# A change to a kernel

A Trainium2 kernel in raw Bass. Each change is traced through the code before it is run; then its result is given, and at the end why.

## The inputs

From the reference program:

~~~python
kernel_name = 'mk_conv_preact_d4_conv_nchw64_r2_d1e8b8'
~~~

The reference program's inputs, by name, type and shape:

~~~text
x: float32 [32, 32, 32, 32]
L0_conv_Wg: float32 [32, 8]
L0_conv_bg: float32 [8]
L0_conv_Wexp: float32 [8, 32, 32, 3, 3]
L0_conv_bexp: float32 [8, 32]
L1_conv_w_route: float32 [4, 32]
L1_conv_b_route: float32 [4]
L1_conv_w_experts: float32 [4, 32, 32, 3, 3]
L2_conv_codebook: float32 [512, 32]
L3_conv_w_grid: float32 [18, 32]
L3_conv_b_grid: float32 [18]
L3_conv_w_conv: float32 [32, 32, 3, 3]
~~~

## The kernel

This version passes the check below. Parts that the changes do not touch are left out, as marked.

~~~python
from contextlib import ExitStack
import numpy as np
import concourse.bass as bass
from concourse import mybir
ALU = mybir.AluOpType
ACT = mybir.ActivationFunctionType
AX = mybir.AxisListType
F32 = mybir.dt.float32
I32 = mybir.dt.int32
U32 = mybir.dt.uint32
BF16 = mybir.dt.bfloat16
F16 = mybir.dt.float16
B, C, H, W = 32, 32, 32, 32
PIX = H * W
IMG = 4
GROUPS = B // IMG
P = IMG * C
PS = 8
NV = H // PS + 1
# ... lines 20 to 27 stand in the diff
E1 = 4
G1 = W + 2
TAPS = 9
CODES = 512
CCH = CODES // 128
TILES = PIX // 128
CORN = 4
TROWS = 9 * 128
XP3 = TROWS + G1 + 2
ROW = TAPS * CORN * C
TC = TAPS * C
# ... lines 39 to 44 stand in the diff
          "code_iota", "first_rank", "grid"]
def build(nc, A, out):
    ctx = ExitStack()
    with ctx:
        def sb(name, shape, dt=F32):
            return ctx.enter_context(nc.sbuf_tensor(name, shape, dt))
        def bank(name):
            return ctx.enter_context(nc.psum_tensor(name, [128, 512], F32))
        def sem(name):
            return ctx.enter_context(nc.semaphore(name))
        ident = sb("ident_sb", [128, 128])
        pick = sb("pick_sb", [IMG * E0, 2 * IMG, 128])
        sume = sb("sume_sb", [128, C])
        same = sb("same_sb", [128, 128])
        iota = sb("iota_sb", [128, CODES], F16)
        rank = sb("rank_sb", [PATCHES, IMG, E0])
# ... lines 61 to 67 stand in the diff
        broute = sb("broute", [128, E1])
        cb2 = sb("cb2", [128, CODES])
        negone = sb("negone", [C, 1])
        codes = sb("codes", [128, CCH * C])
        codes_b = sb("codes_b", [128, PARTS, CCH * C], BF16)
        wgrid = sb("wgrid", [128, IMG * 2 * TAPS])
        bgrid = sb("bgrid", [128, 2 * TAPS])
        wc = sb("wc", [128, 3, C])
# ... lines 76 to 83 left out
        xp0 = sb("xp0", [128, G0 * G0])
        arena = sb("arena", [128, IMG * PATCHES * CUT])
        xs0 = arena[0:3 * C, :].rearrange("p (i n s) -> p i n s", i=IMG, s=CUT)
        xs3 = arena[:, 0:2 * TROWS].rearrange("p (b n) -> p b n", b=2)
        cells = arena[:, 2 * TROWS:3 * TROWS]
        cbsq = xlast[0:C, 0:CODES]
# ... lines 90 to 95 stand in the diff
        rt_t = sb("rt_t", [IMG * E0, PATCHES])
        rtb = sb("rtb", [128, 2 * IMG, PATCHES])
        ex0 = sb("ex0", [128, IMG, 2, ROWN])
        blocks = sb("blocks", [128, 2 * NV * ROWN])
        win = blocks[:, 0:PATCHES * WROW].rearrange("p (n s) -> p n s", s=WROW)
        yc = blocks[:, 0:NV * ROWN]
        yb = blocks[:, NV * ROWN:2 * NV * ROWN]
        xp1 = sb("xp1", [128, G1 * G1])
        sm1 = sb("sm1", [128, 4, E1])
        mix = sb("mix", [128, TC])
        bd1 = sb("bd1", [128, TAPS, 128])
# ... lines 107 to 109 left out
        onehot_t = sb("onehot_t", [128, 2, CODES], BF16)
        ident_b = sb("ident_b", [128, 128], BF16)
        top = sb("top", [128, 2, 8])
        code = sb("code", [128, 2, 8], U32)
        q2 = sb("q2", [128, PIX])
# ... lines 115 to 127 stand in the diff
        samp_t = sb("samp_t", [128, 3, 128])
        fin = sb("fin", [128, PIX])
        P0, P1, P2, P3, P4, P5, PT, PO = [bank(f"bank{n}") for n in range(8)]
# ... lines 131 to 139 stand in the diff
        x_loaded = sem("x_loaded")
        x3_ready = sem("x3_ready")
# ... lines 142 to 150 stand in the diff
        route_ready = sem("route_ready")
        route_t = sem("route_t")
        route_t_sb = sem("route_t_sb")
        route_b = sem("route_b")
        conv0_done = sem("conv0_done")
        relu_done = sem("relu_done")
# ... lines 157 to 184 left out
        granted = sem("granted")
# ... lines 186 to 193 left out
        pe_passed, dve_passed = sem("pe_passed"), sem("dve_passed")
# ... lines 195 to 203 left out
        def _(sp):
            sp.sem_inc(stored, STORED_AHEAD)
            def load_x(g):
                sp.wait_ge(x3_ready, g)
                sp.dma_start(xres[:], A["x"].rearrange("(g p) n -> g p n", p=P)[bass.ds(g, 1)]
                             .rearrange("g p n -> (g p) n")).then_inc(x_loaded, 16)
            load_x(0)
            for dst, src in (
                (ident[:], A["ident"]), (pick[:], A["pick_expert"]), (sume[:], A["sum_experts"]),
                (same[:], A["same_image"]), (rank[:], A["first_rank"]), (grid[:], A["grid"]),
                (w0[:], A["Wexp"]), (bexp[:], A["bexp"]), (bg[:], A["bg"].partition_broadcast(PATCHES)),
            ):
                sp.dma_start(dst, src).then_inc(loaded, 16)
# ... lines 217 to 224 stand in the diff
                sp.wait_ge(fin_ready, TILES * (IMG * b + i + 1) + AHEAD)
                sp.wait_ge(stored, 16 * (IMG * b + i) + STORED_AHEAD)
                rows = A["out"].rearrange("(n p) m -> n p m", p=C)
                sp.dma_start(rows[bass.ds(IMG * b + i, 1)].rearrange("n p m -> (n p) m"),
                             fin[C * i:C * (i + 1), :]).then_inc(stored, 16)
# ... lines 230 to 235 stand in the diff
                sp.sem_inc(sp_passed, 1)
                sp.dma_start(win_dram.rearrange("i (c n) s -> (i c) (n s)", c=C),
                             win.rearrange("p n s -> p (n s)")).then_inc(win_out, 16)
                sp.wait_ge(win_out, 16 * (g + 1))
                sp.sem_inc(sp_passed, 1)
                sp.wait_ge(tabled[IMG - 1], 16 * g)
# ... lines 242 to 250 stand in the diff
                sp.wait_ge(y_in, 16 * g)
                for i in range(IMG):
                    sp.dma_start(y_dram[i].rearrange("(p c) s -> c p s", c=C),
                                 yc[C * i:C * (i + 1), :].rearrange("c (p s) -> c p s", s=PS * PS)
                                 ).then_inc(y_out, 16)
                sp.wait_ge(y_out, 16 * IMG * (g + 1))
                sp.dma_start(yb[:], y_dram.rearrange("i (c n) s -> (i c) (n s)", c=C)).then_inc(y_in, 16)
                store(b, 1)
                def shift(i):
                    if i >= 2:
                        sp.wait_ge(cells_t, IMG * g + i - 1)
                    for q in range(CORN):
                        f = (q // 2) * G1 + q % 2
                        sp.dma_start(xs3[C * q:C * (q + 1), i % 2, :],
                                     xp3[C * i:C * (i + 1), f:f + TROWS]).then_inc(xs3_loaded[i % 2], 16)
                def write_table(i):
                    sp.wait_ge(cells_sb, 3 * (IMG * g + i + 1))
                    sp.sem_inc(sp_passed, 1)
                    if not isinstance(g, int):
                        sp.wait_ge(samp_ready, TILES * (IMG * (g - 1) + i + 1))
                        sp.sem_inc(sp_passed, 1)
                    sp.dma_start(table[i].rearrange("(n p) c -> p n c", p=128),
                                 cells.rearrange("p (n c) -> p n c", c=128)).then_inc(tabled[i], 16)
                sp.wait_ge(xn3_ready, g + 1)
# ... lines 275 to 283 left out
            schedule(sp, front, store)
            sp.wait_ge(stored, 16 * B + STORED_AHEAD)
        @block.gpsimd
        def _(pool):
            def seen(n):
                pool.wait_ge(gathered[n % 2], 16 * TAPS * (TILES * IMG // 2 * g + n // 2 + 1))
                pool.sem_inc(tile_ready, 1)
            with pool.Fori(0, GROUPS) as g:
                for i in range(IMG):
                    pool.wait_ge(tabled[i], 16 * (g + 1))
                    for t in range(TILES):
                        n = TILES * i + t
                        pool.wait_ge(granted, IMG * TILES * g + n + 1)
                        pool.sem_inc(pool_passed, 1)
# ... lines 298 to 304 stand in the diff
                seen(IMG * TILES - 1)
        @block.scalar
# ... lines 307 to 323 stand in the diff
            def root(g, n):
                act.wait_ge(var_ready, 4 * g + n + 1)
                act.activation(sd[:], ve[:], ACT.Sqrt).then_inc(sd_ready, 1)
# ... lines 327 to 337 stand in the diff
                        act.wait_ge(conv0_done, 2 * n + h + 1)
                        act.activation(ex0[:, i, h, :], PP[2 * (i % 2) + h][:, 0:ROWN], ACT.Relu,
                                       bias=bexp[:, h:h + 1]).then_inc(relu_done, 1)
                def sums(v):
                    act.wait_ge(sum0_done, NV * g + v + 1 + AHEAD)
                    act.copy(yc[:, bass.ds(v * ROWN, ROWN)], P4[:, 0:ROWN]).then_inc(yc_done, 1)
                def row(v, i, t):
                    relu(v, 0)
                    relu(v, 1)
                    tiles(b, i, t, t + 1)
                    relu(v, 2)
                    tiles(b, i, t + 1, t + 2)
                    relu(v, 3)
                row(0, 0, 6)
                act.wait_ge(win_out, 16 * (g + 1))
                with act.Fori(1, NV) as v:
# ... lines 354 to 364 stand in the diff
                    n = IMG * (TILES * g + t) + i
                    act.wait_ge(score_done, n - 3 + AHEAD)
                    act.copy(xs2[0:C, i, :], xn2[C * i:C * (i + 1), bass.ds(128 * t, 128)]
                             ).then_inc(staged2, 1)
# ... lines 369 to 373 left out
                def codes_out(t):
                    act.wait_ge(q_done, IMG * (TILES * g + t + 1) + AHEAD)
                    act.copy(qx[:, bass.ds(t, 1), :].rearrange("p a c -> p (a c)"), P4[:, 0:128]).then_inc(qx_ready, 1)
# ... lines 377 to 383 left out
                for i in range(IMG):
                    stage(0, i)
                body(0, True, False)
                with act.Fori(1, TILES - 1) as t:
# ... lines 388 to 394 stand in the diff
                         xp3[:, 0:G1 * G1].rearrange("p (h w) -> p h w", w=G1)[:, 1:H + 1, 1:W + 1]
                         ).then_inc(flat3_ready, 1)
                def cells_copy(i):
                    for b in range(3):
# ... lines 399 to 408 left out
                tiles(b, 3, 0, 3)
                cells_copy(2)
                tiles(b, 3, 3, 6)
                cells_copy(3)
                tiles(b, 3, 6, 8)
# ... lines 414 to 419 left out
            def tiles(b, i, first, end):
                if b is not None:
                    for t in range(end - first if isinstance(first, int) else 1):
                        copy_samples(b, i, first + t)
# ... lines 424 to 428 left out
        def _(dve):
            def norm(g, n, src, dst):
                for h in range(2):
                    dve.bn_stats(stats[:, h, :], src[:, h * 512:(h + 1) * 512])
# ... lines 433 to 435 left out
                dve.tensor_scalar(ve[:], mv[:, 1:2], EPS, None, ALU.add).then_inc(var_ready, 1)
# ... lines 437 to 439 left out
                dve.tensor_tensor(nr[:, 1:2], ve[:], nr[:, 0:1], ALU.mult)
                dve.drain()
                dve.tensor_scalar(nr[:, 2:3], nr[:, 1:2], sd[:], 0.5, ALU.add, ALU.mult)
                dve.drain()
                dve.reciprocal(nr[:, 3:4], nr[:, 2:3])
                dve.drain()
                return dve.tensor_scalar(dst, src if len(dst.shape) == 2 else src.rearrange("p (h w) -> p h w", w=W),
# ... lines 447 to 452 stand in the diff
            dve.sem_inc(zeroed, 1)
            def prepare():
                for t in (xp1[:], xp3[:], bd1[:], xs2[:], cb2[C:2 * C, :], cb2[2 * C:, :]):
                    dve.memset(t, 0.0)
# ... lines 457 to 465 stand in the diff
                    if k < PARTS - 1:
                        dve.tensor_tensor(codes_rest, codes[:] if k == 0 else codes_rest, codes_b[:, k, :],
                                          ALU.subtract)
                        dve.drain()
                dve.tensor_tensor(cbsq, cb2[0:C, :], cb2[0:C, :], ALU.mult).then_inc(sq_ready, 1)
                dve.wait_ge(norms_ready, 1)
                dve.tensor_copy(cb2[C:C + 1, :], P0[C:C + 1, :])
                dve.tensor_scalar(cb2[0:C, :], cb2[0:C, :], 2.0, None, ALU.mult)
            def front(g, b):
                clear(b, 0)
                tiles(b, 0, 0, 1)
                dve.wait_ge(x_loaded, 16 * (g + 1))
# ... lines 478 to 503 stand in the diff
                dve.drain()
                dve.tensor_reduce(mx[:, 0], lg[:, 0], AX.X, ALU.max)
                dve.drain()
                def per_image(t):
                    return t.unsqueeze(2).broadcast_to([PATCHES, IMG, E0])
                dve.tensor_tensor(lg[:, 1], lg[:, 0], per_image(mx[:, 0]), ALU.subtract).then_inc(diff_ready, 1)
                dve.tensor_tensor(lg[:, 3], lg[:, 0], per_image(mx[:, 0]), ALU.is_equal)
                dve.drain()
                dve.tensor_tensor(lg[:, 3], lg[:, 3], rank[:], ALU.mult)
# ... lines 513 to 517 left out
                dve.tensor_reduce(mx[:, 2], lg[:, 2], AX.X, ALU.add)
                dve.drain()
                dve.reciprocal(mx[:, 1], mx[:, 2])
                dve.drain()
                dve.tensor_tensor(lg[:, 5], lg[:, 4], per_image(mx[:, 1]), ALU.mult).then_inc(route_ready, 1)
                dve.wait_ge(route_t, g + 1)
                dve.tensor_copy(rt_t[:], P0[0:IMG * E0, 64:64 + PATCHES]).then_inc(route_t_sb, 1)
# ... lines 525 to 530 stand in the diff
                    dve.wait_ge(relu_done, 2 * (n + 1) + AHEAD)
                    e = ex0[:, i].rearrange("p h (n s) -> p h n s", s=PS * PS)
                    r = rtb[:, 2 * i:2 * i + 2, bass.ds(NV * v, NV)].unsqueeze(3)
                    dve.tensor_tensor(e, e, r.broadcast_to([128, 2, NV, PS * PS]), ALU.mult).then_inc(gated, 1)
# ... lines 535 to 541 left out
                    gate(v, 3)
                    residual(b, i, t + 1)
                row(0, 0, 6)
                clear(b, 1)
# ... lines 546 to 552 stand in the diff
                    y = yb[:, ROWN * v:ROWN * v + PS * PS * (W // PS)].rearrange("p (h r q) -> p r h q", r=PS, q=PS)
                    dve.tensor_tensor(x, x, y, ALU.add)
                dve.drain()
                grid1 = xp1[:].rearrange("p (h w) -> p h w", w=G1)[:, 1:H + 1, 1:W + 1]
                norm(g, 1, xres[:], grid1)
                dve.drain()
                dve.tensor_reduce(sm1[:, 0, 0:1], grid1, AX.XY, ALU.add)
                dve.drain()
                dve.tensor_scalar(sm1[:, 3, :], wroute[:], sm1[:, 0, 0:1], 1.0 / PIX, ALU.mult, ALU.mult
                                  ).then_inc(pooled, 1)
                dve.wait_ge(rlog_ready, g + 1)
                dve.tensor_tensor(sm1[:, 1, :], P0[:, 0:E1], broute[:], ALU.add).then_inc(z_ready, 1)
                dve.wait_ge(ez_ready, g + 1)
                dve.tensor_scalar(sm1[:, 2, :], sm1[:, 2, :], 1.0, None, ALU.add)
# ... lines 567 to 569 left out
                dve.tensor_scalar(mix[:], wmix[:, 0, :], sm1[:, 0, 0:1], None, ALU.mult)
                for e in range(1, E1):
                    dve.drain()
                    dve.scalar_tensor_tensor(out=mix[:], in0=wmix[:, e, :], scalar=sm1[:, 0, e:e + 1], in1=mix[:],
                                             op0=ALU.mult, op1=ALU.add)
                dve.drain()
# ... lines 576 to 582 stand in the diff
                    dve.tensor_tensor(x, x, PP[1 + h][:, :], ALU.add).then_inc(x2_ready, 1)
                dve.drain()
                dve.wait_ge(off_done, g)
                norm(g, 2, xres[:], xn2[:]).then_inc(xn2_ready, 1)
                def pair_of_units(t, i):
                    n = IMG * (TILES * g + t) + i
                    for j in range(2):
                        dve.wait_ge(score_done, n + j + 1 + AHEAD)
                        dve.sem_inc(dve_passed, 1)
# ... lines 592 to 596 left out
                    for j in range(2):
                        dve.wait_ge(turned, n + j - 1 + AHEAD)
                        dve.tensor_scalar(onehot[:, j, :], iota[:], code[:, j, 0:1], None, ALU.is_equal
                                          ).then_inc(onehot_ready, 1)
# ... lines 601 to 607 stand in the diff
                    dve.tensor_tensor(q2[:, c], PP[h][:, :], xn2[:, c], ALU.subtract)
                dve.tensor_copy(xlast[P - C:P, :], xfin[P - C:P, :]) if not isinstance(g, int) else None
                dve.drain()
                dve.tensor_tensor(q2[:], q2[:], xn2[:], ALU.add)
                dve.drain()
                dve.tensor_tensor(xfin[:], xres[:], q2[:], ALU.add).then_inc(x3_ready, 1)
                dve.drain()
                dve.wait_ge(xs3_loaded[1], 16 * CORN * IMG // 2 * g)
                norm(g, 3, xfin[:], xp3[:, 0:G1 * G1].rearrange("p (h w) -> p h w", w=G1)[:, 1:H + 1, 1:W + 1]
                     ).then_inc(xn3_ready, 1)
                dve.wait_ge(off_done, g + 1)
                ht = TILES // 2
                for h in range(2):
                    for a in range(2):
# ... lines 622 to 656 stand in the diff
                far = pos[:].rearrange("p a i n -> p a (i n)")
                for q in range(CORN):
                    wy = (far if q // 2 else over)[:, 1]
                    wx = (far if q % 2 else over)[:, 0]
# ... lines 661 to 674 stand in the diff
                    dve.sem_inc(dve_passed, 1)
            def residual(b, i, t):
                if b is None:
                    return
                dve.wait_ge(conv3_done, TILES * (IMG * b + i) + t + 1 + AHEAD)
                src = xlast if i == IMG - 1 and not isinstance(b, int) else xfin
                r = slice(C * i, C * (i + 1))
                dve.tensor_tensor(fin[r, bass.ds(128 * t, 128)], src[r, bass.ds(128 * t, 128)], PO[r, 0:128],
                                  ALU.add).then_inc(fin_ready, 1)
            def samples(b, i, t):
                if b is None:
                    return
# ... lines 687 to 700 stand in the diff
            def tiles(b, i, first, end):
                for t in range(first, end):
                    samples(b, i, t)
                    if t > first:
                        residual(b, i, t - 1)
                residual(b, i, end - 1)
# ... lines 707 to 715 left out
        def _(pe):
            pe.sem_inc(sum0_done, AHEAD)
            pe.sem_inc(score_done, AHEAD)
            pe.sem_inc(q_done, AHEAD)
# ... lines 720 to 739 stand in the diff
                             ident[0:PATCHES, 0:PATCHES]).then_inc(route_t, 1)
                pe.wait_ge(route_t_sb, g + 1)
                pe.wait_ge(cells_sb, 3 * IMG * g)
# ... lines 743 to 748 stand in the diff
                    n = IMG * (NV * g + v) + i
# ... lines 750 to 756 stand in the diff
                        m.then_inc(conv0_done, 1)
                def add_up(v):
                    pe.wait_ge(gated, IMG * (NV * g + v + 1))
                    pe.wait_ge(yc_done, NV * g + v + AHEAD)
# ... lines 761 to 765 left out
                def row(v, i, t):
                    conv(v, 0)
                    if not isinstance(v, int):
                        add_up(v - 1)
                    conv(v, 1)
                    turn_samples(b, i, t)
                    conv(v, 2)
                    convolve(b, i, t)
                    turn_samples(b, i, t + 1)
                    conv(v, 3)
                    convolve(b, i, t + 1)
                row(0, 0, 6)
# ... lines 778 to 784 stand in the diff
                grid1 = xp1[:].rearrange("p (h w) -> p h w", w=G1)
                for h in range(2):
                    for k in range(TAPS):
                        y = H // 2 * h + k // 3
                        m = pe.matmul(PP[1 + h][:, :], bd1[:, k, :], grid1[:, y:y + H // 2, k % 3:k % 3 + W],
# ... lines 790 to 801 stand in the diff
                    pe.wait_ge(staged2, n + 1)
                    pe.wait_ge(onehot_ready, n - 3 + AHEAD)
                    pe.matmul(SCORES[i][:, :], xs2[:, i, :], cb2[:], start=True, stop=True).then_inc(score_done, 1)
                def turn(t, i):
# ... lines 806 to 835 left out
                        turn(TILES - 1, i + 1)
                    pick_code(TILES - 1, i)
                pe.wait_ge(qx_ready, TILES * (g + 1))
                for t in range(TILES):
# ... lines 840 to 846 stand in the diff
                    n = IMG * 2 * TAPS
                    m = pe.matmul(PP[t // ht][:, n * (t % ht):n * (t % ht + 1)],
                                  xn2[:, 128 * t:128 * (t + 1)], wgrid[:], start=True, stop=True)
                m.then_inc(off_done, 1)
                def table_t(i):
                    pe.wait_ge(xs3_loaded[i % 2], 16 * CORN * (IMG // 2 * g + i // 2 + 1))
                    pe.wait_ge(cells_sb, 3 * (IMG * g + i))
                    for c in range(TROWS // 128):
                        m = pe.transpose(PP[2 + c // 4][:, 128 * (c % 4):128 * (c % 4 + 1)],
                                         xs3[:, i % 2, 128 * c:128 * (c + 1)], ident[:])
# ... lines 857 to 859 left out
                tiles(b, 3, 0, 3)
                table_t(2)
                tiles(b, 3, 3, 6)
                table_t(3)
                tiles(b, 3, 6, 8)
            def convolve(b, i, t):
                if b is None:
                    return
                n = TILES * (IMG * b + i) + t
                pe.wait_ge(samp_sb, 2 * (n + 1))
                pe.wait_ge(fin_ready, n + AHEAD)
                for r in range(3):
                    k = min(128, TC - 128 * r)
                    m = pe.matmul(PO[C * i:C * (i + 1), 0:128], wc[0:k, r, :], samp_t[0:k, r, :],
                                  start=(r == 0), stop=(r == 2))
                m.then_inc(conv3_done, 1)
            def turn_samples(b, i, t):
                if b is None:
                    return
                pe.wait_ge(samp_ready, TILES * (IMG * b + i) + t + 1)
                for r in range(3):
                    k = min(128, TC - 128 * r)
                    m = pe.transpose(PT[0:k, 128 * r:128 * (r + 1)], samp[:, 128 * r:128 * r + k], ident[:])
                m.then_inc(samp_turned, 1)
            def tiles(b, i, first, end):
                for t in range(first, end):
                    if t > first:
                        convolve(b, i, t - 1)
                    turn_samples(b, i, t)
                convolve(b, i, end - 1)
            def image_tiles(b, i):
                turn_samples(b, i, 0)
                with pe.Fori(1, TILES) as t:
                    convolve(b, i, t - 1)
# ... lines 894 to 900 stand in the diff
    for i in range(IMG):
        for e in range(E0):
            pick[i * E0 + e, 2 * i + e // HALF, (e % HALF) * C:(e % HALF + 1) * C] = 1
    grid = np.zeros((128, 2, TILES, TAPS), f)
    base = np.linspace(-1.0, 1.0, W, dtype=f)
    koff = np.linspace(-2 / (W - 1), 2 / (W - 1), 3, dtype=f)
    for t in range(TILES):
        for p in range(128):
            y, x = divmod(128 * t + p, W)
            for k in range(TAPS):
                grid[p, 0, t, k] = base[x] + koff[k % 3]
                grid[p, 1, t, k] = base[y] + koff[k // 3]
    return {
        "ident": np.eye(128, dtype=f),
# ... lines 915 to 917 left out
        "code_iota": np.tile(np.arange(CODES, dtype=f), (128, 1)),
        "first_rank": np.tile(np.arange(E0, 0, -1, dtype=f), (PATCHES, IMG, 1)),
        "grid": grid.reshape(128, 2, TILES * TAPS),
    }
def kernel(**inputs):
# ... lines 923 to 925 left out
    arrays = {
        "x": a["x"].reshape(B * C, PIX),
        "Wg": a["L0_conv_Wg"],
        "bg": np.broadcast_to(a["L0_conv_bg"], (IMG, E0)),
        "Wexp": a["L0_conv_Wexp"].transpose(3, 2, 4, 0, 1).reshape(3 * C, 3, 2, HALF * C),
        "bexp": a["L0_conv_bexp"].reshape(2, HALF * C).T,
        "w_route": a["L1_conv_w_route"].T,
        "b_route": a["L1_conv_b_route"],
        "w_mix": a["L1_conv_w_experts"].transpose(2, 0, 3, 4, 1).reshape(C, E1, TC),
        "codebook": a["L2_conv_codebook"],
        "codebook_t": a["L2_conv_codebook"].T,
        "w_grid": a["L3_conv_w_grid"].T,
        "b_grid": a["L3_conv_b_grid"],
        "w_conv": a["L3_conv_w_conv"].transpose(2, 3, 1, 0).reshape(TC, C),
# ... lines 940 to 943 left out
    aps = {k: nc.dram_tensor(f"in_{k}", arrays[f"in_{k}"].shape, mybir.dt.from_np(arrays[f"in_{k}"].dtype),
                             kind="ExternalInput").ap() for k in INPUTS}
    aps["out"] = nc.dram_tensor("out", (B * C, PIX), F32, kind="ExternalOutput").ap()
    build(nc, aps, aps["out"])
    r = run_bass_kernel_spmd(nc, [arrays], core_ids=[0])
    return r.results[0]["out"].reshape(B, C, H, W)
~~~

## The check

Each version is built for the chip and then run in the instruction-level simulator with its race detector on. The run must end, and the outputs must be finite and agree with the reference within bounds. A version can fail by a data race, a semaphore race, a deadlock, NaN or inf, wrong values, a read of memory that it has not written, or a refusal by the build. The simulator fills memory that was never written with NaN and refuses most reads of bytes that still belong to an earlier tile. The race detector takes semaphore waits and drains, with what follows from them, as order. Queue order serves between TensorE's matmuls and transposes, except in the row-tile case below; on another engine it does not order a compute instruction's write after an earlier compute instruction's read, whatever the distance. It also counts as data races, when nothing orders them, two engines on one PSUM bank and 32-partition quadrant, reads included; two matmuls from different row tiles of one tiling mode into one bank and quadrant; and two Pool instructions in which different Q7 cores both read or both write the same 16 partitions, the cores being counted from each operand's start partition. A wait on an engine's compute instruction covers its earlier compute instructions. Most reads of SBUF or PSUM bytes last written under another tensor's name are refused, padding included.

## Change 1, to the kernel above

~~~diff
--- before.py
+++ after.py
@@ -20,8 +20,8 @@
 PATCHES = NV * NV
 WIN = PS + 2
 G0 = NV * PS + 2
-WROW = WIN * WIN + 1
-CUT = PS * WIN + 1
+WROW = WIN * WIN
+CUT = PS * WIN
 E0 = 8
 HALF = 4
 ROWN = NV * PS * PS
@@ -39,6 +39,7 @@
 EPS = 1e-5
 AHEAD = 3
 STORED_AHEAD = 16 * (IMG + 1)
+WHOLE = float(3 << 22)
 PARTS = 3
 INPUTS = ["x", "Wg", "bg", "Wexp", "bexp", "w_route", "b_route", "w_mix", "codebook", "codebook_t",
           "w_grid", "b_grid", "w_conv", "ident", "pick_expert", "sum_experts", "same_image",
@@ -61,7 +62,7 @@
         grid = sb("grid_sb", [128, 2, TILES * TAPS])
         w0 = sb("w0", [3 * C, 3, 2, 128])
         bexp = sb("bexp_sb", [128, 2])
-        wg = sb("wg_sb", [3 * C, E0])
+        wg = sb("wg_sb", [128, IMG * E0])
         bg = sb("bg_sb", [PATCHES, IMG, E0])
         wmix = sb("wmix", [128, E1, TC])
         wroute = sb("wroute", [128, E1])
@@ -90,6 +91,9 @@
         iota_f = xfin[:, 0:CODES]
         codes_rest = xfin[:, CODES:CODES + CCH * C]
         qx = arena[:, 0:PIX].rearrange("p (t c) -> p t c", c=128)
+        wsum = sb("wsum", [128, PATCHES])
+        feat = sb("feat", [PATCHES, 128])
+        feat_t = sb("feat_t", [128, PATCHES])
         rowsum = sb("rowsum", [128, G0, NV])
         lg = sb("lg", [PATCHES, 6, IMG, E0])
         mx = sb("mx", [PATCHES, 3, IMG])
@@ -115,13 +119,11 @@
         xp3 = sb("xp3", [128, XP3])
         NK = IMG * TILES * TAPS
         pos = sb("pos", [128, 2, IMG, TILES * TAPS])
-        cell_i = sb("cell_i", [128, 2 * NK], I32)
         cell = sb("cell", [128, 2, NK])
         over = sb("over", [128, 2, NK])
-        idx = sb("idx_sb", [128, IMG, TILES, TAPS])
+        idx = sb("idx_sb", [128, IMG, TILES, TAPS], U32)
+        wlast = sb("wlast", [128, TILES, TAPS * CORN])
         wq = sb("wq", [128, IMG, TILES, TAPS * CORN])
-        idx_slot = sb("idx_slot", [128, TILES, TAPS], U32)
-        w_slot = sb("w_slot", [128, TILES, TAPS * CORN])
         ring = sb("ring", [128, TILES, ROW])
         pair = sb("pair", [128, TAPS, 2, C])
         samp = sb("samp", [128, TC])
@@ -131,9 +133,11 @@
         PP = [P0, P1, P2, P3, P4]
         SCORES = [P0, P1, P3, P5]
         win_dram = nc.dram_tensor("windows", [IMG, C * PATCHES, WROW], F32).ap()
+        sum_dram = nc.dram_tensor("window_means", [IMG, C * PATCHES], F32).ap()
         y_dram = nc.dram_tensor("y_patches", [IMG, C * PATCHES, PS * PS], F32).ap()
         table = [nc.dram_tensor(f"cells_{i}", [TROWS, CORN * C], F32).ap() for i in range(IMG)]
         loaded = sem("loaded")
+        loaded_later = sem("loaded_later")
         zeroed = sem("zeroed")
         sq_ready = sem("sq_ready")
         norms_ready = sem("norms_ready")
@@ -142,9 +146,13 @@
         var_ready = sem("var_ready")
         sd_ready = sem("sd_ready")
         win_ready = sem("win_ready")
-        prepared = sem("prepared")
         win_out = sem("win_out")
         xs0_loaded = sem("xs0_loaded")
+        wsum_ready = sem("wsum_ready")
+        wsum_out = sem("wsum_out")
+        feat_loaded = sem("feat_loaded")
+        feat_turned = sem("feat_turned")
+        feat_sb = sem("feat_sb")
         logit_ready = sem("logit_ready")
         diff_ready = sem("diff_ready")
         exp_ready = sem("exp_ready")
@@ -217,8 +225,10 @@
             sp.wait_ge(zeroed, 1)
             for i in range(IMG):
                 r = slice(C * i, C * (i + 1))
+                sp.dma_start(wg[r, E0 * i:E0 * (i + 1)], A["Wg"]).then_inc(loaded, 16)
+            for i in range(IMG):
+                r = slice(C * i, C * (i + 1))
                 sp.dma_start(wgrid[r, 2 * TAPS * i:2 * TAPS * (i + 1)], A["w_grid"]).then_inc(loaded, 16)
-            sp.dma_start(wg[2 * C:3 * C, :], A["Wg"]).then_inc(loaded, 16)
             def store(b, i):
                 if b is None:
                     return
@@ -230,6 +240,11 @@
             def front(g, b):
                 if b is not None:
                     load_x(g)
+                sp.wait_ge(wsum_ready, g + 1)
+                sp.dma_start(sum_dram.rearrange("i (c n) -> (i c) n", c=C), wsum[:]).then_inc(wsum_out, 16)
+                sp.wait_ge(wsum_out, 16 * (g + 1))
+                sp.dma_start(feat[:].rearrange("n (i c) -> n i c", i=IMG),
+                             sum_dram.rearrange("i (n c) -> n i c", c=C)).then_inc(feat_loaded, 16)
                 sp.wait_ge(win_ready, g + 1)
                 sp.sem_inc(sp_passed, 1)
                 sp.wait_ge(xs0_loaded, 16 * 3 * IMG * g)
@@ -242,9 +257,8 @@
                 sp.sem_inc(sp_passed, 1)
                 for i in range(IMG):
                     for dy in range(3):
-                        n = CUT if dy == 2 else CUT - 1
-                        sp.dma_start(xs0[C * dy:C * (dy + 1), i, :, 0:n],
-                                     win_dram[i].rearrange("(p c) s -> c p s", c=C)[:, :, dy * WIN:dy * WIN + n]
+                        sp.dma_start(xs0[C * dy:C * (dy + 1), i, :, :],
+                                     win_dram[i].rearrange("(p c) s -> c p s", c=C)[:, :, dy * WIN:dy * WIN + CUT]
                                      ).then_inc(xs0_loaded, 16)
                 store(b, 0)
                 sp.wait_ge(yc_done, NV * (g + 1) + AHEAD)
@@ -298,7 +312,7 @@
                         for k in range(TAPS):
                             pool.indirect_dma_start(
                                 ring[:, t, CORN * C * k:CORN * C * (k + 1)], None, table[i],
-                                bass.IndirectOffsetOnAxis(ap=idx_slot[:, t, k:k + 1], axis=0),
+                                bass.IndirectOffsetOnAxis(ap=idx[:, i, t, k:k + 1], axis=0),
                             ).then_inc(gathered[t % 2], 16)
                         if n > 0:
                             seen(n - 1)
@@ -307,17 +321,17 @@
         def _(act):
             for i in range(IMG):
                 r = slice(C * i, C * (i + 1))
-                act.dma_start(wmix[r], A["w_mix"]).then_inc(loaded, 16)
-                act.dma_start(wroute[r], A["w_route"]).then_inc(loaded, 16)
-            act.dma_start(broute[:], A["b_route"].partition_broadcast(128)).then_inc(loaded, 16)
-            act.dma_start(cb2[0:C, :], A["codebook_t"]).then_inc(loaded, 16)
+                act.dma_start(wmix[r], A["w_mix"]).then_inc(loaded_later, 16)
+                act.dma_start(wroute[r], A["w_route"]).then_inc(loaded_later, 16)
+            act.dma_start(broute[:], A["b_route"].partition_broadcast(128)).then_inc(loaded_later, 16)
+            act.dma_start(cb2[0:C, :], A["codebook_t"]).then_inc(loaded_later, 16)
             act.dma_start(codes[:].rearrange("p (k c) -> p k c", c=C),
-                          A["codebook"].rearrange("(k p) c -> p k c", p=128)).then_inc(loaded, 16)
-            act.dma_start(iota_f, A["code_iota"]).then_inc(loaded, 16)
-            act.dma_start(bgrid[:], A["b_grid"].partition_broadcast(128)).then_inc(loaded, 16)
+                          A["codebook"].rearrange("(k p) c -> p k c", p=128)).then_inc(loaded_later, 16)
+            act.dma_start(iota_f, A["code_iota"]).then_inc(loaded_later, 16)
+            act.dma_start(bgrid[:], A["b_grid"].partition_broadcast(128)).then_inc(loaded_later, 16)
             for r in range(3):
                 n = min(128, TC - 128 * r)
-                act.dma_start(wc[0:n, r, :], A["w_conv"][128 * r:128 * r + n, :]).then_inc(loaded, 16)
+                act.dma_start(wc[0:n, r, :], A["w_conv"][128 * r:128 * r + n, :]).then_inc(loaded_later, 16)
             act.sem_inc(relu_done, AHEAD)
             act.sem_inc(turned_sb, AHEAD)
             act.sem_inc(yc_done, AHEAD)
@@ -327,11 +341,9 @@
             def front(g, b):
                 tiles(b, 0, 0, 1)
                 root(g, 0)
-                if b is None:
-                    act.wait_ge(loaded, LOADS)
-                tiles(b, 0, 1, 6)
                 act.wait_ge(diff_ready, g + 1)
                 act.activation(lg[:, 2], lg[:, 1], ACT.Exp).then_inc(exp_ready, 1)
+                tiles(b, 0, 1, 6)
                 def relu(v, i):
                     n = IMG * (NV * g + v) + i
                     for h in range(2):
@@ -354,11 +366,11 @@
                     sums(v - 1)
                     row(v, 1, 2 * v - 2)
                 sums(NV - 1)
-                tiles(b, 2, 0, 3)
+                tiles(b, 2, 0, 4)
                 root(g, 1)
                 act.wait_ge(z_ready, g + 1)
                 act.activation(sm1[:, 2, :], sm1[:, 1, :], ACT.Exp, scale=-1.0).then_inc(ez_ready, 1)
-                tiles(b, 2, 3, 7)
+                tiles(b, 2, 4, 8)
                 root(g, 2)
                 act.wait_ge(xn2_ready, g + 1)
                 def stage(t, i):
@@ -388,7 +400,6 @@
                     body(t, False, False)
                 body(TILES - 1, False, True)
                 codes_out(TILES - 1)
-                tiles(b, 2, 7, 8)
                 root(g, 3)
                 act.wait_ge(xn3_ready, g + 1)
                 act.copy(xn2[:].rearrange("p (h w) -> p h w", w=W),
@@ -447,6 +458,7 @@
                                          mv[:, 0:1], nr[:, 3:4], ALU.subtract, ALU.mult)
             dve.sem_inc(onehot_ready, AHEAD)
             dve.sem_inc(fin_ready, AHEAD)
+            dve.memset(wg[:], 0.0)
             dve.memset(wgrid[:], 0.0)
             dve.memset(xp0[:], 0.0)
             dve.drain()
@@ -457,9 +469,12 @@
                 dve.drain()
                 dve.memset(xs2[C:C + 1, :, :], 1.0)
                 dve.memset(negone[:], -1.0)
-                dve.wait_ge(loaded, LOADS)
+                dve.wait_ge(loaded_later, LOADS_LATER)
                 dve.tensor_copy(iota[:], iota_f)
                 dve.tensor_copy(ident_b[:], ident[:])
+                g = grid[:].rearrange("p a (t k) -> p a t k", k=TAPS)
+                bias = bgrid[:].rearrange("p (k a) -> p a k", a=2).unsqueeze(2)
+                dve.tensor_tensor(g, g, bias.broadcast_to([128, 2, TILES, TAPS]), ALU.add)
                 for k in range(PARTS):
                     dve.tensor_copy(codes_b[:, k, :], codes[:] if k == 0 else codes_rest)
                     dve.drain()
@@ -478,26 +493,25 @@
                 grid0 = xp0[:].rearrange("p (h w) -> p h w", w=G0)
                 norm(g, 0, xres[:], grid0[:, 1:H + 1, 1:W + 1])
                 dve.drain()
-                for v in range(NV):
-                    a = grid0[:, PS * v:PS * v + WIN, :]
-                    dve.tensor_copy(win[:, NV * v:NV * (v + 1), 0:WIN * WIN].rearrange("p n (r q) -> p n r q", q=WIN),
-                                    bass.AP(a.tensor, a.offset, [a.ap[0], [PS, NV], [G0, WIN], [1, WIN]]))
                 a = xp0[:]
                 dve.tensor_reduce(rowsum[:], bass.AP(a.tensor, a.offset, [a.ap[0], [G0, G0], [PS, NV], [1, WIN]]),
                                   AX.X, ALU.add)
                 dve.drain()
                 a = rowsum[:]
-                dve.tensor_reduce(win[:, :, WIN * WIN].rearrange("p (v h) -> p v h", h=NV),
+                dve.tensor_reduce(wsum[:].rearrange("p (v h) -> p v h", h=NV),
                                   bass.AP(a.tensor, a.offset, [a.ap[0], [PS * NV, NV], [1, NV], [NV, WIN]]),
                                   AX.X, ALU.add)
                 dve.drain()
-                dve.tensor_scalar(win[:, :, WIN * WIN], win[:, :, WIN * WIN], 1.0 / (WIN * WIN), None, ALU.mult
-                                  ).then_inc(win_ready, 1)
+                dve.tensor_scalar(wsum[:], wsum[:], 1.0 / (WIN * WIN), None, ALU.mult).then_inc(wsum_ready, 1)
+                for v in range(NV):
+                    a = grid0[:, PS * v:PS * v + WIN, :]
+                    m = dve.tensor_copy(win[:, NV * v:NV * (v + 1), :].rearrange("p n (r q) -> p n r q", q=WIN),
+                                        bass.AP(a.tensor, a.offset, [a.ap[0], [PS, NV], [G0, WIN], [1, WIN]]))
+                m.then_inc(win_ready, 1)
                 if b is None:
-                    prepare()
-                    dve.drain()
-                    dve.sem_inc(prepared, 1)
-                tiles(b, 0, 1, 6)
+                    dve.wait_ge(loaded, LOADS)
+                dve.wait_ge(feat_turned, g + 1)
+                dve.tensor_copy(feat_t[:], P0[:, 128:128 + PATCHES]).then_inc(feat_sb, 1)
                 dve.wait_ge(logit_ready, g + 1)
                 dve.tensor_tensor(lg[:, 0], P0[0:PATCHES, 0:IMG * E0].rearrange("p (i e) -> p i e", i=IMG),
                                   bg[:], ALU.add)
@@ -525,6 +539,9 @@
                 dve.wait_ge(route_b, g + 1)
                 dve.tensor_copy(rtb[:], P1[:, 0:2 * IMG * PATCHES].rearrange("p (k n) -> p k n", n=PATCHES)
                                 ).then_inc(route_ready, 1)
+                if b is None:
+                    prepare()
+                tiles(b, 0, 1, 6)
                 dve.drain()
                 def gate(v, i):
                     n = IMG * (NV * g + v) + i
@@ -546,7 +563,7 @@
                 with dve.Fori(1, NV) as v:
                     row(v, 1, 2 * v - 2)
                 clear(b, 2)
-                tiles(b, 2, 0, 3)
+                tiles(b, 2, 0, 4)
                 dve.wait_ge(y_in, 16 * (g + 1))
                 for v in range(H // PS):
                     x = xres[:, PS * W * v:PS * W * (v + 1)].rearrange("p (r h q) -> p r h q", r=PS, q=PS)
@@ -576,7 +593,7 @@
                 for i in range(IMG):
                     r = slice(C * i, C * (i + 1))
                     dve.tensor_copy(bd1[r, :, r], mix[r, :].rearrange("p (k o) -> p k o", o=C)).then_inc(bd_ready, 1)
-                tiles(b, 2, 3, 7)
+                tiles(b, 2, 4, 8)
                 for h in range(2):
                     dve.wait_ge(conv1_done, 2 * g + h + 1)
                     x = xres[:, 512 * h:512 * (h + 1)]
@@ -601,7 +618,6 @@
                 with dve.Fori(0, TILES) as t:
                     pair_of_units(t, 0)
                     pair_of_units(t, 2)
-                tiles(b, 2, 7, 8)
                 for h in range(2):
                     c = slice(512 * h, 512 * (h + 1))
                     dve.wait_ge(qx_turned, 2 * g + h + 1)
@@ -622,35 +638,31 @@
                         src = PP[h][:, 0:ht * IMG * 2 * TAPS].rearrange(
                             "p (t i k a) -> p a i t k", t=ht, i=IMG, a=2)[:, a]
                         dst = pos[:, a].rearrange("p i (t k) -> p i t k", k=TAPS)[:, :, ht * h:ht * (h + 1), :]
-                        bias = bgrid[:].rearrange("p (k a) -> p a k", a=2)[:, a].unsqueeze(1).unsqueeze(1)
-                        dve.tensor_tensor(dst, src, bias.broadcast_to([128, IMG, ht, TAPS]), ALU.add)
-                dve.drain()
-                for a in range(2):
-                    dve.tensor_tensor(pos[:, a], pos[:, a],
-                                      grid[:, a:a + 1, :].broadcast_to([128, IMG, TILES * TAPS]), ALU.add)
+                        at = grid[:, a].rearrange("p (t k) -> p t k", k=TAPS)[:, ht * h:ht * (h + 1)].unsqueeze(1)
+                        dve.tensor_tensor(dst, src, at.broadcast_to([128, IMG, ht, TAPS]), ALU.add)
+                if b is not None:
+                    dve.tensor_copy(wlast[:], wq[:, IMG - 1])
                 dve.drain()
                 p = pos[:].rearrange("p a i n -> p (a i n)")
                 f = cell[:].rearrange("p a n -> p (a n)")
                 o = over[:].rearrange("p a n -> p (a n)")
-                dve.tensor_scalar(p, p, 1.0, 0.5, ALU.add, ALU.mult)
-                dve.drain()
-                dve.tensor_scalar(p, p, float(W - 1), -1.0, ALU.mult, ALU.max)
-                dve.drain()
-                dve.tensor_scalar(p, p, float(W), None, ALU.min)
-                dve.drain()
-                dve.tensor_copy(cell_i[:], p)
-                dve.drain()
-                dve.tensor_copy(f, cell_i[:])
-                dve.drain()
-                dve.tensor_tensor(o, f, p, ALU.is_gt)
-                dve.drain()
-                dve.tensor_tensor(f, f, o, ALU.subtract)
-                dve.drain()
-                dve.tensor_scalar(f, f, float(W - 1), None, ALU.min)
+                dve.tensor_scalar(p, p, (W - 1) / 2, (W - 1) / 2 + 1, ALU.mult, ALU.add)
+                dve.drain()
+                dve.tensor_scalar(p, p, 0.0, float(W + 1), ALU.max, ALU.min)
+                dve.drain()
+                dve.tensor_scalar(f, p, float(W), WHOLE, ALU.min, ALU.add)
+                dve.drain()
+                dve.scalar_tensor_tensor(out=o, in0=f, scalar=WHOLE, in1=p, op0=ALU.subtract, op1=ALU.is_gt)
+                dve.drain()
+                dve.scalar_tensor_tensor(out=f, in0=f, scalar=WHOLE, in1=o, op0=ALU.subtract, op1=ALU.subtract)
                 dve.drain()
                 dve.tensor_tensor(p, p, f, ALU.subtract)
-                dve.scalar_tensor_tensor(out=idx[:].rearrange("p i t k -> p (i t k)"), in0=cell[:, 1],
-                                         scalar=float(G1), in1=cell[:, 0], op0=ALU.mult, op1=ALU.add)
+                def indices(i, j):
+                    n = TILES * TAPS
+                    dve.scalar_tensor_tensor(out=idx[:, i:j].rearrange("p i t k -> p (i t k)"),
+                                             in0=cell[:, 1, n * i:n * j], scalar=float(G1), in1=cell[:, 0, n * i:n * j],
+                                             op0=ALU.mult, op1=ALU.add)
+                indices(0, IMG if b is None else IMG - 1)
                 dve.drain()
                 dve.tensor_scalar(o, p, -1.0, 1.0, ALU.mult, ALU.add)
                 dve.drain()
@@ -661,14 +673,11 @@
                     dve.tensor_tensor(wq[:].rearrange("p i t (k q) -> p (i t k) q", q=CORN)[:, :, q], wx, wy, ALU.mult)
                 dve.drain()
                 if b is None:
-                    for t in range(TILES):
-                        stage_slot(0, t)
+                    dve.sem_inc(granted, TILES)
                 clear(b, 3)
                 tiles(b, 3, 0, TILES)
-            def stage_slot(i, t):
-                dve.tensor_copy(w_slot[:, bass.ds(t, 1), :], wq[:, i, bass.ds(t, 1), :])
-                dve.tensor_scalar(idx_slot[:, bass.ds(t, 1), :], idx[:, i, bass.ds(t, 1), :], float(G1 + 1), None,
-                                  ALU.add).then_inc(granted, 1)
+                if b is not None:
+                    indices(IMG - 1, IMG)
             def clear(b, i):
                 if b is not None:
                     dve.wait_ge(stored, 16 * (IMG * (b - 1) + i + 1) + STORED_AHEAD)
@@ -687,14 +696,14 @@
                 n = TILES * (IMG * b + i) + t
                 dve.wait_ge(tile_ready, n + 1)
                 s = ring[:, bass.ds(t, 1), :].rearrange("p a (n c) -> p (a n) c", c=C)
-                w = w_slot[:, bass.ds(t, 1), :].rearrange("p a n -> p (a n)").unsqueeze(2)
+                w = wlast[:, bass.ds(t, 1)] if i == IMG - 1 and not isinstance(b, int) else wq[:, i, bass.ds(t, 1)]
+                w = w.rearrange("p a n -> p (a n)").unsqueeze(2)
                 dve.tensor_tensor(s, s, w.broadcast_to([128, TAPS * CORN, C]), ALU.mult)
                 dve.drain()
                 s = ring[:, bass.ds(t, 1), :].rearrange("p a (k y n) -> p (a k) y n", k=TAPS, y=2)
-                dve.tensor_tensor(pair[:].rearrange("p k x c -> p k (x c)"), s[:, :, 0], s[:, :, 1], ALU.add)
-                dve.drain()
-                if not (isinstance(b, int) and i == IMG - 1):
-                    stage_slot((i + 1) % IMG, t)
+                dve.tensor_tensor(pair[:].rearrange("p k x c -> p k (x c)"), s[:, :, 0], s[:, :, 1], ALU.add
+                                  ).then_inc(granted, 1)
+                dve.drain()
                 dve.wait_ge(samp_turned, n + AHEAD)
                 dve.tensor_tensor(samp[:].rearrange("p (k c) -> p k c", c=C), pair[:, :, 0], pair[:, :, 1],
                                   ALU.add).then_inc(samp_ready, 1)
@@ -720,20 +729,15 @@
             pe.sem_inc(turned, AHEAD)
             pe.sem_inc(samp_turned, AHEAD)
             pe.sem_inc(conv3_done, AHEAD)
-            pe.wait_ge(sq_ready, 1)
-            pe.matmul(P0[C:C + 1, :], negone[:], cbsq, start=True, stop=True).then_inc(norms_ready, 1)
             def front(g, b):
                 tiles(b, 0, 0, 1)
-                tiles(b, 0, 1, 6)
+                pe.wait_ge(feat_loaded, 16 * (g + 1))
+                pe.sem_inc(pe_passed, 1)
                 if b is None:
-                    pe.wait_ge(prepared, 1)
-                    pe.sem_inc(pe_passed, 1)
-                pe.wait_ge(xs0_loaded, 16 * 3 * IMG * (g + 1))
-                pe.sem_inc(pe_passed, 1)
-                for i in range(IMG):
-                    m = pe.matmul(P0[0:PATCHES, E0 * i:E0 * (i + 1)], xs0[2 * C:3 * C, i, :, CUT - 1],
-                                  wg[2 * C:3 * C, :], start=True, stop=True)
-                m.then_inc(logit_ready, 1)
+                    pe.wait_ge(loaded, LOADS)
+                pe.transpose(P0[:, 128:128 + PATCHES], feat[:], ident[0:PATCHES, 0:PATCHES]).then_inc(feat_turned, 1)
+                pe.wait_ge(feat_sb, g + 1)
+                pe.matmul(P0[0:PATCHES, 0:IMG * E0], feat_t[:], wg[:], start=True, stop=True).then_inc(logit_ready, 1)
                 pe.wait_ge(route_ready, 2 * g + 1)
                 pe.sem_inc(pe_passed, 1)
                 pe.transpose(P0[0:IMG * E0, 64:64 + PATCHES], lg[:, 5].rearrange("p i e -> p (i e)"),
@@ -743,6 +747,12 @@
                 for k in range(2 * IMG):
                     m = pe.matmul(P1[:, PATCHES * k:PATCHES * (k + 1)], pick[:, k, :], rt_t[:], start=True, stop=True)
                 m.then_inc(route_b, 1)
+                if b is None:
+                    pe.wait_ge(sq_ready, 1)
+                    pe.matmul(P0[C:C + 1, :], negone[:], cbsq, start=True, stop=True).then_inc(norms_ready, 1)
+                tiles(b, 0, 1, 6)
+                pe.wait_ge(xs0_loaded, 16 * 3 * IMG * (g + 1))
+                pe.sem_inc(pe_passed, 1)
                 pe.wait_ge(route_ready, 2 * g + 2)
                 pe.sem_inc(pe_passed, 1)
                 def conv(v, i):
@@ -750,7 +760,7 @@
                     pe.wait_ge(relu_done, 2 * (n - 1) + AHEAD)
                     for h in range(2):
                         for dx in range(3):
-                            a = xs0[:, i, bass.ds(NV * v, NV), dx:CUT - 1]
+                            a = xs0[:, i, bass.ds(NV * v, NV), dx:CUT]
                             a = bass.AP(a.tensor, a.offset, [a.ap[0], [CUT, NV], [WIN, PS], [1, PS]])
                             m = pe.matmul(PP[2 * (i % 2) + h][:, 0:ROWN], w0[:, dx, h, :], a,
                                           start=(dx == 0), stop=(dx == 2))
@@ -778,7 +788,7 @@
                 with pe.Fori(1, NV) as v:
                     row(v, 1, 2 * v - 2)
                 add_up(NV - 1)
-                tiles(b, 2, 0, 3)
+                tiles(b, 2, 0, 4)
                 pe.wait_ge(pooled, g + 1)
                 pe.matmul(P0[:, 0:E1], same[:], sm1[:, 3, :], start=True, stop=True).then_inc(rlog_ready, 1)
                 pe.wait_ge(bd_ready, IMG * (g + 1))
@@ -790,12 +800,12 @@
                                       start=(k == 0), stop=(k == TAPS - 1))
                         if k == TAPS // 2:
                             if h:
-                                convolve(b, 2, 4)
-                            turn_samples(b, 2, 3 + 2 * h)
+                                convolve(b, 2, 5)
+                            turn_samples(b, 2, 4 + 2 * h)
                     m.then_inc(conv1_done, 1)
-                    convolve(b, 2, 3 + 2 * h)
-                    turn_samples(b, 2, 4 + 2 * h)
-                convolve(b, 2, 6)
+                    convolve(b, 2, 4 + 2 * h)
+                    turn_samples(b, 2, 5 + 2 * h)
+                convolve(b, 2, 7)
                 pe.wait_ge(x2_ready, 2 * (g + 1))
                 def scores(t, i):
                     n = IMG * (TILES * g + t) + i
@@ -840,7 +850,6 @@
                     m = pe.transpose(PP[t // 4][:, 128 * (t % 4):128 * (t % 4 + 1)], qx[:, t, :], ident[:])
                     if t % 4 == 3:
                         m.then_inc(qx_turned, 1)
-                tiles(b, 2, 7, 8)
                 pe.wait_ge(flat3_ready, g + 1)
                 ht = TILES // 2
                 for t in range(TILES):
@@ -894,7 +903,8 @@
                     turn_samples(b, i, t)
                 convolve(b, i, TILES - 1)
             schedule(pe, front, image_tiles)
-LOADS = 16 * (10 + IMG + 2 * IMG + 5 + 3)
+LOADS = 16 * (9 + 2 * IMG)
+LOADS_LATER = 16 * (2 * IMG + 5 + 3)
 def constants():
     f = np.float32
     pick = np.zeros((IMG * E0, 2 * IMG, 128), f)
~~~

### Trace

1. The hunks in order.
 - Constants: `WROW` 101→100, `CUT` 81→80; `WHOLE` = 12582912.
 - Tensors: `wg` becomes [128, 32]; new `wsum`, `feat`, `feat_t`, `wlast`; `idx` becomes U32; `cell_i`, `idx_slot`, `w_slot` go. `arena` shrinks with `CUT`.
 - DRAM and semaphores: `sum_dram`, `loaded_later`, five `wsum`/`feat` semaphores; `prepared` goes.
 - SP: `wg` in four block loads; `wsum` out and `feat` in; `xs0` loads of `CUT`.
 - Pool: gathers index from `idx`.
 - ACT: its loads count on `loaded_later`; its wait on `loaded` goes; tile splits move.
 - DVE: `wg` memset, grid bias in `prepare`, window means first, `feat_t`, `prepare()` moved after `rtb`, a new floor, `indices`, `wlast`, the grant.
 - PE: `feat` transpose, one logit matmul, the norms matmul moved into `front`, the wait on `prepared` removed, tile splits.
 - `LOADS`, `LOADS_LATER`.

2. Load counts. The SP list has 9 entries, then 4 `wg` and 4 `wgrid`: 17, and `LOADS` = 16 * (9 + 8). ACT issues 8 in its loop, then `broute`, `cb2`, `codes`, `iota_f`, `bgrid`, then 3 `wc`: 16, and `LOADS_LATER` = 16 * (8 + 5 + 3). Both match. ACT's first loaded operand is `bexp` in `relu`, behind `conv0_done`, which PE raises after `pe.wait_ge(loaded, LOADS)`. `wc` reaches PE through `sq_ready`, raised by DVE after its wait on `loaded_later`.

3. Does the new mean path read unwritten bytes? `wg` is zeroed, drained, then `zeroed` is raised; SP waits for it before the four diagonal blocks. `wsum` is [128, 25]; the store reads it after `wsum_ready`; the return load waits `wsum_out`, 16 * (g + 1). `feat` is [25, 128] and fully filled by "n i c". The transpose gives `P0[:, 128:153]`, and DVE copies all 128 rows into `feat_t`. The logit matmul has K = 128, M = 25, N = 32, after `feat_sb`. At g = 1, rewriting `wsum` follows DVE's earlier wait on `feat_turned`, which stands behind both DMAs. Legal and ordered.

4. Window shapes. For dy = 2 the slice starts at 20 and ends at 100 = `WROW`. Conv reads up to dx + 7 * 10 + 7 = 79 for dx = 2, inside `CUT` = 80. The `xs0` view is 4 * 25 * 80 = 8000 columns, the width of `arena`.

5. The floor. Position is now shifted by one: p = g * 15.5 + 16.5, clamped to 0..33. Adding 1.5 * 2^23 rounds to an integer; subtracting `WHOLE` and the `is_gt` correction gives the floor. At p = 33 the cell is 32, weight 1 on cell 33, which is the zero border. The old index offset `G1 + 1` is absorbed by the shift, and the largest row is 32 * 34 + 32 = 1120, below 1152. The bias is now added to `grid` once; that only changes rounding.

6. Can Pool read an index that is being replaced? For group g with b = g - 1, Pool may still gather image 3 of b. `indices(0, IMG - 1)` leaves `idx[:, 3]` alone, and image 2's gathers have been seen through `tile_ready`. `idx[:, 3]` is written after `tiles(b, 3, 0, TILES)`, which waited on all eight image-3 tiles. Its next gather needs a grant from `samples(b, 2, t)` one trip on, later on DVE and past drains. The weights of image 3 are kept in `wlast`, copied and drained before `wq` is rewritten; the final integer b reads `wq`, which nothing rewrites.

7. Grants: the first front gives 8 through `sem_inc` after a drain; each `samples` adds one on the instruction that finishes reading the ring slot. Pool's need for unit n is n + 1, so it runs at most eight tiles ahead, one full ring. The eight surplus grants at the end wake nothing.

8. The moved block in the first front. PE now runs, in order:
 - `m.then_inc(route_b, 1)`;
 - `pe.wait_ge(sq_ready, 1)`;
 - `pe.matmul(P0[C:C + 1, :], negone[:], cbsq, ...).then_inc(norms_ready, 1)`;
 - `tiles(None, ...)`, which does nothing;
 - `pe.wait_ge(xs0_loaded, 16 * 3 * IMG * (g + 1))`, 192;
 - `pe.wait_ge(route_ready, 2 * g + 2)`, 2;
 - `conv(0, 0)`.
 The old order had `prepared` between the norms matmul and any later use of `P0`.

9. Who reads the norms, and when? DVE in `prepare`: `dve.wait_ge(norms_ready, 1)` then `dve.tensor_copy(cb2[C:C + 1, :], P0[C:C + 1, :])`, 512 columns of partition 32. Does something hold PE until that copy is over?
 - `route_ready` reaches 2 on the `rtb` copy, which stands before `prepare()` on DVE, so it says nothing of the later copy.
 - `xs0_loaded` descends from `win_ready`, also raised by DVE before `prepare()`.
 - In `conv`, n = 0, so the wait is `relu_done` >= 2 * (-1) + 3 = 1, and ACT has already added 3.

 None of the three carries the copy.

10. What `conv(0, 0)` touches. For i = 0, h = 0 the output is `PP[0][:, 0:ROWN]`, that is `P0`, all 128 partitions, columns 0 to 319. It overlaps row 32 in columns 0 to 319 and shares the bank and quadrant 32-63 for the rest. The first matmul follows the norms matmul on PE with only already meetable waits between, while DVE starts its copy on `norms_ready`. The Trainium skill's PSUM page says the hardware does not arbitrate a TensorE write against a VectorE read of one bank and quadrant, and that such overlaps must be semaphore-guarded. Nothing orders this pair; the copied norms could also be overwritten by conv partial sums.

11. Other `P0` uses near it are ordered: the logit read precedes `route_ready` 1, the `rt_t` read precedes `route_t_sb`, and `feat_t` precedes `feat_sb`. The scaling of `cb2` precedes `xn2_ready`, so scores are safe. The shifted tile splits agree: DVE and ACT use 0..4 and 4..8 for image 2, and PE convolves 4, 5, 6, 7.

12. Weighing. Loads, means, floor, indices and grants close. The one fault is PE's first conv write into `P0` against DVE's unguarded read of the norms in `prepare`. It lies in the first group, the missing order holds on every schedule, and the race detector judges order, so a data race on bank `P0` is forecast before any wrong value is compared.

Verdict before the run: it fails with a data race (chance of passing: 5 in 100).

### Result

The version failed with a data race.

~~~text
PsumBankConflict: PSUM bank conflict (core 0): PE WRITE(bank0) and the earlier DVE READ(bank0) both use PSUM bank 0, partitions 32-63, and nothing orders them: the earlier instruction is DVE instruction #51 and engine PE is only synchronized with DVE instructions through #50.
Prior Instruction I-2484 : DVE TensorCopy wait:S[norms_ready]>=1 out=[dt.float32@cb2_set+16384:[[512, 1], [1, 512]]] in=[dt.float32@bank0_set+16384:[[512, 1], [1, 512]]] 
Current Instruction I-3808 :  PE Matmult wait:S[relu_done]>=1 out=[dt.float32@bank0_set:[[512, 128], [1, 320]]] in=[dt.float32@arena_set:[[8000, 96], [10, 40], [1, 8]], dt.float32@w0_set:[[768, 96], [1, 128]]] start_tensor_calc=True stop_tensor_calc=False tile_size=(128, 128) tile_position=(0, 0) 
~~~

## Trying a fix

Steps 8 to 10 found this fault. DVE #51, I-2484, is the norms copy from `P0` into `cb2`; PE's I-3808 is the first matmul of `conv(0, 0)`, ordered only through #50. A repair can make PE wait for that copy's completion, as removing `prepared` took that order away.

~~~diff
--- before.py
+++ after.py
@@ -142,4 +142,5 @@
         sq_ready = sem("sq_ready")
         norms_ready = sem("norms_ready")
+        norms_sb = sem("norms_sb")
         x_loaded = sem("x_loaded")
         x3_ready = sem("x3_ready")
@@ -485,5 +486,5 @@
                 dve.tensor_tensor(cbsq, cb2[0:C, :], cb2[0:C, :], ALU.mult).then_inc(sq_ready, 1)
                 dve.wait_ge(norms_ready, 1)
-                dve.tensor_copy(cb2[C:C + 1, :], P0[C:C + 1, :])
+                dve.tensor_copy(cb2[C:C + 1, :], P0[C:C + 1, :]).then_inc(norms_sb, 1)
                 dve.tensor_scalar(cb2[0:C, :], cb2[0:C, :], 2.0, None, ALU.mult)
             def front(g, b):
@@ -751,4 +752,5 @@
                     pe.wait_ge(sq_ready, 1)
                     pe.matmul(P0[C:C + 1, :], negone[:], cbsq, start=True, stop=True).then_inc(norms_ready, 1)
+                    pe.wait_ge(norms_sb, 1)
                 tiles(b, 0, 1, 6)
                 pe.wait_ge(xs0_loaded, 16 * 3 * IMG * (g + 1))
~~~

The copy's increment now precedes every convolution write to `P0`. There is no cycle: the copy needs only `norms_ready`, which PE raises before its new wait, and the loads behind `loaded_later` do not depend on PE. The semaphore is raised once and awaited once, so its count never depends on the group. One extra semaphore is a small risk. A fault hidden behind the first group, in the moved tiles or index reuse, is the larger one, though the traced orders there close. Chance of passing: 88 in 100.

The patched version passed the check.

The run confirms that waiting for the norms copy removes the reported conflict and that no other fault shows in the simulator; the patched version was not run on a chip. The patch cures the fault and keeps the whole change. It gives up only the chance, in the first group, for PE to start `conv(0, 0)` while the copy runs. The wait could as well stand just before `conv(0, 0)`.

## Why change 1 failed

The rule, in the Trainium skill's PSUM page, is that two engines on one bank and quadrant need an order. In the passing kernel, `dve.drain()`, `dve.sem_inc(prepared, 1)` and PE's `pe.wait_ge(prepared, 1)` stood between copy and reuse. The page says that an overlap raises an error and corrupts reads, and a late copy would read conv sums, so the result on a chip can be wrong.

The trace in hindsight. Step 9 decided it: it took each wait between the norms matmul and `conv(0, 0)` and showed that none carries the norms copy; step 10 named the bank and quadrant. That the patched version keeps the means path, loads, floor, indices and grants and passes supports steps 2 to 7 in the simulator. The trace named no second fault, and the run showed none.

To carry over. When a change moves one-time preparation later and drops its completion semaphore, list each PSUM bank and quadrant that the preparation uses and check that the next use of it by another engine is ordered after that use, by a wait of its own or through a chain of waits.
